# A change to a kernel

A Trainium2 kernel in raw Bass. Each change is traced through the code before it is run; then its result is given, and at the end why.

## The inputs

From the reference program:

~~~python
kernel_name = 'mk_cond_resid_d4_seqx_r4_8e9143'
~~~

The reference program's inputs, by name, type and shape:

~~~text
x: float32 [16, 256, 256]
itok_B_0_7: int32 [16]
condB_zX: float32 [16]
condB_zY: float32 [16]
condB_zR: float32 [16]
fside_BxSxS_0: float32 [16, 256, 256]
itok_B_18_1004: int32 [16]
itok_B_0_2: int32 [16]
L0_cond_weight: float32 [8, 256, 256]
L0_cond_bias: float32 [8, 256]
L2_cond_Wq: float32 [256, 256]
L2_cond_bq: float32 [256]
L2_cond_Wk: float32 [256, 256]
L2_cond_bk: float32 [256]
L2_cond_Wv: float32 [256, 256]
L2_cond_bv: float32 [256]
L2_cond_Wo: float32 [256, 256]
L2_cond_bo: float32 [256]
L2_cond_b_prev: float32 [1, 1, 256]
L2_cond_b_self: float32 [1, 1, 256]
L3_cond_wi: float32 [5, 256, 1024]
L3_cond_wo: float32 [5, 1024, 256]
L3_cond_swi: float32 [2, 256, 1024]
L3_cond_swo: float32 [2, 1024, 256]
L3_cond_g1: float32 [768, 256]
L3_cond_g2: float32 [256, 3]
~~~

## The kernel

This version passes the check below. Parts that the changes do not touch are left out, as marked.

~~~python
from contextlib import ExitStack
import numpy as np
import concourse.bass as bass
from concourse import mybir
ALU = mybir.AluOpType
ACT = mybir.ActivationFunctionType
F32 = mybir.dt.float32
F32R = mybir.dt.float32r
BF16 = mybir.dt.bfloat16
F16 = mybir.dt.float16
I32 = mybir.dt.int32
AX_X = mybir.AxisListType.X
P = 128
B = 16
S = 256
D = 256
C = D // P
H = 16
DH = D // H
SCALE = 1.0 / DH ** 0.5
HALF = H // 2
F = 1024
FC = F // P
NE = 3
CHOSEN = 2
STEPS = 4
LSTEPS = NE * STEPS
VW = 3 * DH + 1
ROWS_MAX = 3 * DH + 1
# ... lines 30 to 55 stand in the diff
        return
    eng.wait_ge(sem, value)
def build(nc, x, side, seq_len, subject, label, z, w0, b0, wqkvo, vecs, bv, wi, wo, swi, swo,
          g1, g2, consts, iota, out):
    with ExitStack() as ctx:
        def sb(name, shape, dt=F32):
            return ctx.enter_context(nc.sbuf_tensor(name, shape, dt))
        def bank(name):
            return ctx.enter_context(nc.psum_tensor(name, [P, 512], F32))
        def sem(name):
            return ctx.enter_context(nc.semaphore(name))
# ... lines 67 to 76 left out
        vec = sb("vec", [P, C, NVEC])
# ... lines 78 to 84 left out
        label_sb = sb("label_sb", [1, B], I32)
# ... lines 86 to 88 left out
        b0_sb = sb("b0_sb", [P, C])
        z_sb = sb("z_sb", [P, 3])
# ... lines 91 to 97 stand in the diff
        s_lo = sb("s_lo", [P, C, S], F32R)
        p_hi = sb("p_hi", [P, C, S], F32R)
        p_lo = sb("p_lo", [P, C, S], F32R)
# ... lines 101 to 108 stand in the diff
        x3_lo = sb("x3_lo", [P, C, S], F32R)
        q_rows = sb("q_rows", [P, HALF, S], F32R)
        k_rows = sb("k_rows", [P, HALF, S], F32R)
        v_self = sb("v_self", [P, C, D])
        v_cols = sb("v_cols", [P, C, H, VW], BF16)
        s_self = sb("s_self", [P, C, H])
        s_max = sb("s_max", [P, C, H])
# ... lines 116 to 128 stand in the diff
        mask_dram = nc.dram_tensor("mask_scratch", (B, S), F32R, kind="Internal").ap()
        front_bank = [bank("front0"), bank("front1")]
        pv_bank = [bank("pv0"), bank("pv1")]
# ... lines 132 to 138 left out
        rows_set = sem("rows_set")
# ... lines 140 to 145 left out
        filled = sem("filled")
        freed_act = sem("freed_act")
        freed_dve = sem("freed_dve")
        hi_done = sem("hi_done")
        x1_split = sem("x1_split")
        x2_split = sem("x2_split")
# ... lines 152 to 157 stand in the diff
        v_split = sem("v_split")
# ... lines 159 to 169 stand in the diff
        hid_filled = sem("hid_filled")
        hid_hi_done = sem("hid_hi_done")
# ... lines 172 to 177 left out
        logits_read = sem("logits_read")
        gate_exp = sem("gate_exp")
# ... lines 180 to 186 stand in the diff
            return t[:, :].rearrange("p (c t) -> p c t", c=C)
# ... lines 188 to 196 stand in the diff
            return w_in, w_out
        block = ctx.enter_context(nc.Block())
        @block.sync
        def _(sp):
            def load_x(b):
                sp.dma_start(x_nat[:, :, :], x[bass.ds(b, 1)].rearrange("o (n p) d -> p (o n) d", p=P)).then_inc(x_in, 16)
            def load_s(b):
                sp.dma_start(s_nat[:, :, :], side[bass.ds(b, 1)].rearrange("o (n p) d -> p (o n) d", p=P)).then_inc(s_in, 16)
            def chooser(row, b, count):
                return sp.value_load(row[0:1, bass.ds(b, 1)], min_val=0, max_val=count - 1)
# ... lines 207 to 211 left out
            def load_wi(kind):
                sp.dma_start(raw[:, :].rearrange("p (k f) -> p k f", k=C),
                             wi[bass.ds(kind, 1)].rearrange("o (k p) f -> p (o k) f", p=P)).then_inc(raw_in, 16)
            def load_wo(kind):
                sp.dma_start(raw[:, :].rearrange("p (f d) -> p f d", d=D),
                             wo[bass.ds(kind, 1)].rearrange("o (f p) d -> p (o f) d", p=P)).then_inc(raw_in, 16)
            def load_shared(n):
                if n % 2 == 0:
                    sp.dma_start(raw[:, :].rearrange("p (k f) -> p k f", k=C),
                                 swi[n // 2].rearrange("(k p) f -> p k f", p=P)).then_inc(raw_in, 16)
                else:
# ... lines 223 to 237 stand in the diff
                    load_w0(who)
                elif name == "sT":
                    wait_filled(sp, i, "sT")
                    load_s(nxt)
                    if first:
                        sp.wait_ge(w_split, 1)
# ... lines 244 to 261 stand in the diff
                    load_small(nxt, who)
                    wait_freed_dve(sp, i, "kp")
# ... lines 264 to 283 stand in the diff
                    load_wi(kind)
            def store(j):
                wait(sp, out_copied, C, j, C)
                sp.dma_start(out[bass.ds(j, 1)].rearrange("o (n p) d -> p (o n) d", p=P), out_nat[:, :, :]).then_inc(stored, 16)
            sp.dma_start(subject_sb[:, :], subject).then_inc(consts_in, 16)
            sp.dma_start(label_sb[:, :], label).then_inc(consts_in, 16)
# ... lines 290 to 299 left out
            sp.dma_start(e_out[:, 0, :, :].rearrange("p c t -> p (c t)"), consts[:, P:5 * P]).then_inc(consts_in, 16)
            sp.dma_start(head_ones[:, :], consts[:, 5 * P:5 * P + C * H]).then_inc(consts_in, 16)
            sp.dma_start(iota_sb[:, :], iota).then_inc(consts_in, 16)
            sp.dma_start(len_sb[:, :], seq_len).then_inc(consts_in, 16)
            sp.dma_start(bv_row[:, :], bv.to_broadcast([P, D])).then_inc(consts_in, 16)
# ... lines 305 to 307 left out
            sp.dma_start(mask_dram.bitcast(F32), mask_rows[:, :].bitcast(F32)).then_inc(stored, 16)
            sp.wait_ge(stored, 16)
# ... lines 310 to 315 stand in the diff
                for name in BOTH:
                    if name == "out1":
# ... lines 318 to 320 left out
            kind = chooser(label_sb, B - 1, wo.shape[0])
            wait(sp, w_split, 2, B - 1, 5)
            load_wo(kind)
            store(B - 1)
            sp.wait_ge(x_in, 16 * (B + 1))
# ... lines 326 to 330 left out
        def _(pe):
# ... lines 332 to 335 left out
            def linear(n):
                return (lin_hi[:, n, :].rearrange("p (k f) -> p k f", k=C),
                        lin_lo[:, n, :].rearrange("p (k f) -> p k f", k=C))
            def feature_major(psum, w, a_hi, a_lo):
                for c in range(C):
                    for k in range(C):
                        last = product(psum[:, c * S:(c + 1) * S], w[0][:, k, c * P:(c + 1) * P],
                                       w[1][:, k, c * P:(c + 1) * P], a_hi[:, k, :], a_lo[:, k, :], k == 0, k == C - 1)
                return last
# ... lines 345 to 350 left out
            def transposed(psum, src):
                for c in range(C):
                    for t in range(C):
                        last = nc.tensor.transpose(psum[:, c * S + t * P:c * S + (t + 1) * P],
                                                   src[:, t, c * P:(c + 1) * P], ident[:, :])
                return last
            def open_bank(i, name):
                u, turn = USE[name] - 2, i
                if u < 0:
                    u, turn = u + NU, i - 1
# ... lines 361 to 382 stand in the diff
                if name == "xT":
                    wait(pe, x_in, 16, i, 16)
# ... lines 385 to 399 left out
                elif name == "lap":
                    wait(pe, x1_split, 1, i, 1)
                    for c in range(C):
                        acc = psum[:, c * S:(c + 1) * S]
# ... lines 404 to 417 left out
                elif name == "kp":
                    wait(pe, x2_split, 1, i, 1)
                    last = feature_major(psum, linear(1), x_hi, x_lo)
                elif name == "vp":
                    last = token_major(psum, linear(2), x_hi, x_lo)
# ... lines 423 to 430 stand in the diff
                                                k_rows[at:at + ROWS_MAX, slot, :], start=True, stop=True)
                elif name == "mT":
                    wait(pe, max_done, 1, i, 1)
                    for t in range(C):
                        last = nc.tensor.transpose(psum[0:H, t * P:(t + 1) * P], s_max[:, t, :], ident[:, :])
# ... lines 436 to 455 stand in the diff
                if s == 0:
                    wait(pe, x3_split, 1, j, 1)
                    pe.wait_ge(w_split, 4)
                if s == CHOSEN * STEPS:
                    wait(pe, w_split, 2, j, 5)
                if s >= 2:
                    wait(pe, hid_split, LSTEPS, j, s - 1)
                psum = hid_bank[s % 2]
                for f in range(2):
                    at = (2 * (s % STEPS) + f) * P
# ... lines 466 to 469 left out
            def project(s, j):
                e = s // STEPS
                (_, hi), (_, lo) = expert_w(exp_hi, e), expert_w(exp_lo, e)
                wait(pe, hid_split, LSTEPS, j, s + 1)
                if s and s % STEPS == 0:
                    wait(pe, e_out_done, NE, j, e)
                if s == CHOSEN * STEPS:
                    wait(pe, w_split, 2, j, 6)
                for f in range(2):
                    n = 2 * (s % STEPS) + f
                    for c in range(C):
                        last = product(out_bank[c][:, 0:S], hi[:, n, c * P:(c + 1) * P], lo[:, n, c * P:(c + 1) * P],
# ... lines 482 to 489 stand in the diff
                        project(s - 1, j)
                elif name == "Lend":
                    project(LSTEPS - 1, j)
                elif name == "gate":
                    wait(pe, e_out_done, NE, j, NE)
                    for c in range(C):
                        for n in range(NE * C):
                            e = (CHOSEN, 0, 1)[n // C]
                            last = nc.tensor.matmul(out_bank[0][:, c:c + 1], gate1[:, n, c * P:(c + 1) * P],
                                                    e_out[:, e, n % C, 0:1], start=(n == 0), stop=(n == NE * C - 1))
                    last.then_inc(gate_done, 1)
                elif name == "logits":
                    wait(pe, gate_relu, 1, j, 1)
                    for c in range(C):
                        last = nc.tensor.matmul(out_bank[1][:, 0:3], gate_h[:, c, :], gate2[:, c, :],
                                                start=(c == 0), stop=(c == C - 1))
                    last.then_inc(logits_done, 1)
                elif name in ("out0", "out1"):
                    t = int(name[3])
                    if t == 0:
                        wait(pe, mixed, 1, j, 1)
                    wait(pe, hid_split, LSTEPS, j, LSTEPS - 1 + t)
                    for c in range(C):
                        last = nc.tensor.transpose(hid_bank[t][:, c * P:(c + 1) * P],
                                                   e_out[:, CHOSEN, c, t * P:(t + 1) * P], ident[:, :])
                    last.then_inc(hid_filled, 1)
            pe.wait_ge(lin_in, 64)
            pe.wait_ge(consts_in, 16 * 11)
            for c in range(C):
                for k in range(C):
                    at = k * D + c * P
                    nc.tensor.matmul(pv_bank[0][:, c:c + 1], raw[:, at:at + P], vec[:, k, B_SELF:B_SELF + 1],
                                     start=(k == 0), stop=(k == C - 1))
            for c in range(C):
                for k in range(C):
                    at = C * D + k * D + c * P
# ... lines 526 to 529 left out
            pe.wait_ge(lin_split, 1)
            for name in FRONT:
# ... lines 532 to 543 stand in the diff
                wait_filled(act, i, name)
                psum = chunked(front_psum(name))
                if bias is None:
                    last = nc.scalar.activation(dst[:, :, :], psum, ACT.Copy)
                else:
                    for c in range(C):
                        last = nc.scalar.activation(dst[:, c, :], psum[:, c, :], ACT.Identity, bias=bias[:, c:c + 1])
                last.then_inc(hi_done, 1)
            def front(name, i):
                if name == "xT":
                    wait_filled(act, i, name)
# ... lines 555 to 561 stand in the diff
                elif name == "ks":
                    wait_filled(act, i, name)
# ... lines 564 to 566 left out
                    last.then_inc(freed_act, 1)
# ... lines 568 to 574 stand in the diff
                    wait(act, pv_done, H, i - 1, H)
# ... lines 576 to 578 left out
                elif name == "mT":
                    wait(act, d_self_done, 1, i, 1)
                    nc.scalar.activation(p_self[:, :, :], d_self[:, :, :], ACT.Exp, scale=SCALE).then_inc(p_self_done, 1)
# ... lines 582 to 594 stand in the diff
            def keep_output(e, j):
                wait(act, step_done, LSTEPS, j, (e + 1) * STEPS)
# ... lines 597 to 604 stand in the diff
                        wait(act, step_done, LSTEPS, j, s - 1)
                    nc.scalar.activation(hid_hi[:, s % 2, :], hid_bank[s % 2][:, :], ACT.Relu).then_inc(hid_hi_done, 1)
                    if s and s % STEPS == 0:
                        keep_output(s // STEPS - 1, j)
                elif name == "Lend":
                    keep_output(NE - 1, j)
                elif name == "logits":
                    wait(act, logits_read, 1, j, 1)
                    nc.scalar.activation(gate_s[:, 4:7], gate_s[:, 1:4], ACT.Exp).then_inc(gate_exp, 1)
                elif name in ("out0", "out1"):
                    t = int(name[3])
                    wait(act, hid_filled, LSTEPS + C, j, LSTEPS + t + 1)
                    if t == 0:
                        wait(act, stored, 16, j, 16)
                    nc.scalar.activation(out_nat[:, t, :], hid_bank[t][:, 0:D], ACT.Copy).then_inc(out_copied, 1)
            act.wait_ge(consts_set, 4)
            act.wait_ge(rows_set, 3)
            for name in FRONT:
# ... lines 623 to 639 stand in the diff
        def _(dve):
            linked = {}
            def link(ins, sem_, per_turn, turn):
                linked[sem_] = linked.get(sem_, 0) + 1
                ins.then_inc(sem_, 1)
                wait(dve, sem_, per_turn, turn, linked[sem_])
            def lo_part(i, name, hi, lo, bias=None):
                wait(dve, hi_done, NHI, i, HI_OF[name])
                psum = chunked(front_psum(name))
                if bias is None:
                    return nc.vector.tensor_tensor(lo[:, :, :], psum, hi[:, :, :].bitcast(F32), ALU.subtract)
                for c in range(C):
                    last = nc.vector.scalar_tensor_tensor(lo[:, c, :], psum[:, c, :], bias[:, c:c + 1],
                                                          hi[:, c, :].bitcast(F32), ALU.add, ALU.subtract)
                return last
            def front(name, i):
                def linkf(ins):
                    link(ins, front_link, FRONT_LINKS, i)
                def split(src, hi, lo):
                    linkf(nc.vector.tensor_copy(hi[:, :, :], src[:, :, :]))
                    return nc.vector.tensor_tensor(lo[:, :, :], src[:, :, :], hi[:, :, :].bitcast(F32), ALU.subtract)
# ... lines 661 to 667 left out
                elif name == "x1":
# ... lines 669 to 673 left out
                    nc.vector.scalar_tensor_tensor(x1T[:, 1, :], psum[:, 1, :], b0_sb[:, 1:2], x1T[:, 1, :],
                                                   ALU.add, ALU.add).then_inc(freed_dve, 1)
                    wait_freed_dve(dve, i, name)
                    split(x1T, x_hi, x_lo).then_inc(x1_split, 1)
                    nc.vector.tensor_tensor(lapy[:, :, 1:S - 1], x1T[:, :, 0:S - 2], x1T[:, :, 2:S], ALU.add)
                    linkf(nc.vector.tensor_scalar(lapy[:, :, 0:S:S - 1], x1T[:, :, 1:S - 1:S - 3], 2.0, None, ALU.mult))
                    linkf(nc.vector.scalar_tensor_tensor(lapy[:, :, :], x1T[:, :, :], -2.0, lapy[:, :, :], ALU.mult, ALU.add))
                    linkf(nc.vector.tensor_scalar(react[:, :, :], x1T[:, :, :], z_neg[:, :], z_one[:, :], ALU.mult, ALU.add))
# ... lines 682 to 687 stand in the diff
                    for c in range(C):
# ... lines 689 to 700 stand in the diff
                        last = nc.vector.tensor_tensor(v_self[:, t, :], psum[:, t, :], bv_row[:, :], ALU.add)
                    last.then_inc(freed_dve, 1)
                elif name == "self":
                    wait_filled(dve, i, name)
                    nc.vector.tensor_copy(s_self[:, :, :], front_psum(name)[:, 0:C * H].rearrange("p (t h) -> p t h", h=H)
                                          ).then_inc(freed_dve, 1)
                elif name == "kp":
                    lo_part(i, name, p_hi, p_lo, ebias[:, 2, :]).then_inc(freed_dve, 1)
# ... lines 709 to 713 left out
                elif name[0] == "S":
                    h = int(name[1:])
                    wait_filled(dve, i, name)
                    nc.vector.tensor_reduce(s_max[:, :, h:h + 1], psum, AX_X, ALU.max).then_inc(freed_dve, 1)
# ... lines 718 to 723 left out
                elif name == "mT":
                    wait_filled(dve, i, name)
                    rows = front_psum(name)[0:H, 0:S]
# ... lines 727 to 734 stand in the diff
                    for t in range(C):
                        sums = pv_bank[t][:, 0:HALF * VW].rearrange("p (h w) -> p h w", w=VW)
                        nc.vector.tensor_reduce(att[:, t, HALF * DH * half:HALF * DH * (half + 1)].rearrange("p (h d) -> p h d", d=DH),
# ... lines 738 to 743 stand in the diff
                        sums = att[:, :, :].rearrange("p t (h d) -> p (t h) d", d=DH)
                        flat = [P, C * H, DH]
                        linkf(nc.vector.tensor_tensor(own, own, p_self[:, :, :].rearrange("p t h -> p (t h)").unsqueeze(2).to_broadcast(flat),
                                                      ALU.mult))
                        nc.vector.reciprocal(den[:, :, :], den[:, :, :])
# ... lines 749 to 768 stand in the diff
                                                   hid_hi[:, s % 2, :].bitcast(F32), ALU.max, ALU.subtract).then_inc(hid_split, 1)
                elif name == "gate":
                    wait(dve, gate_done, 1, j, 1)
                    nc.vector.tensor_scalar(gate_h[:, :, :], out_bank[0][:, 0:C].unsqueeze(2).to_broadcast([P, C, P]), 0.0, None,
                                            ALU.max).then_inc(gate_relu, 1)
                elif name == "logits":
                    wait(dve, logits_done, 1, j, 1)
                    linke(nc.vector.tensor_reduce(gate_s[:, 0:1], out_bank[1][:, 0:3], AX_X, ALU.max))
                    nc.vector.tensor_scalar(gate_s[:, 1:4], out_bank[1][:, 0:3], gate_s[:, 0:1], None, ALU.subtract
                                            ).then_inc(logits_read, 1)
                elif name == "mix":
                    wait(dve, gate_exp, 1, j, 1)
                    linke(nc.vector.tensor_reduce(gate_s[:, 7:8], gate_s[:, 4:7], AX_X, ALU.add))
                    linke(nc.vector.reciprocal(gate_s[:, 8:9], gate_s[:, 7:8]))
                    linke(nc.vector.tensor_scalar(gate_s[:, 9:12], gate_s[:, 4:7], gate_s[:, 8:9], None, ALU.mult))
                    y = e_out[:, CHOSEN, :, :]
                    linke(nc.vector.scalar_tensor_tensor(y, y, gate_s[:, 9:10], x3T[:, :, :], ALU.mult, ALU.add))
                    linke(nc.vector.scalar_tensor_tensor(y, e_out[:, 0, :, :], gate_s[:, 10:11], y, ALU.mult, ALU.add))
# ... lines 787 to 799 stand in the diff
            nc.vector.tensor_tensor(lin_lo[:, :, :].rearrange("p n f -> p (n f)"), raw[:, :],
                                    lin_hi[:, :, :].rearrange("p n f -> p (n f)").bitcast(F32), ALU.subtract).then_inc(lin_split, 1)
            dve.wait_ge(consts_in, 16 * 11)
            nc.vector.tensor_copy(lap_mats[:, :], e_out[:, 0, :, :].rearrange("p c t -> p (c t)")).then_inc(consts_set, 1)
            nc.vector.tensor_copy(len_f[:, :], len_sb[:, :]).then_inc(consts_set, 1)
            dve.wait_ge(consts_set, 3)
            nc.vector.tensor_scalar(mask_rows[:, :], iota_sb[:, :], len_f[:, :], MASKED, ALU.is_ge, ALU.mult).then_inc(mask_set, 1)
# ... lines 807 to 809 left out
            nc.vector.tensor_tensor(ebias[:, 2, :], pv_bank[0][:, 2:6:2], vec[:, :, BK], ALU.add).then_inc(consts_set, 1)
            dve.wait_ge(consts_set, 4)
# ... lines 812 to 818 stand in the diff
                pool.wait_ge(raw_in, 16 * (n + 1))
# ... lines 820 to 822 left out
                nc.gpsimd.tensor_tensor(exp_lo[:, n // 2, cols], raw[:, :], exp_hi[:, n // 2, cols].bitcast(F32),
                                        ALU.subtract).then_inc(w_split, 1)
            def split_chosen(n, j):
                wait(pool, chosen_hi, 2, j, n + 1)
                cols = slice(n * C * F, (n + 1) * C * F)
# ... lines 828 to 838 stand in the diff
                    for t in range(C):
                        v = v_prev[:, t, :].rearrange("p (h d) -> p h d", d=DH)
                        rest = v_rest[:, t, :].rearrange("p (h d) -> p h d", d=DH)
                        part = [v_cols[:, t, :, n * DH:(n + 1) * DH] for n in range(3)]
                        nc.gpsimd.tensor_tensor(part[1], v, part[0], ALU.subtract)
                        nc.gpsimd.tensor_tensor(rest, v, part[0], ALU.subtract).then_inc(v_link, 1)
# ... lines 845 to 849 left out
                elif name == "S8" and first:
# ... lines 851 to 859 stand in the diff
            pool.wait_ge(rows_set, 3)
            for name in FRONT:
# ... lines 862 to 866 left out
            split_chosen(1, B - 1)
def kernel(**inputs):
# ... lines 869 to 875 stand in the diff
                      a["L2_cond_Wo"][v_perm, :]])
# ... lines 877 to 880 left out
    lap = np.zeros((D, D), np.float32)
    for m in range(D):
        lap[m, m] = -2.0
        for k in (m - 1, m + 1):
            lap[k if 0 <= k < D else 2 * m - k, m] += 1.0
# ... lines 886 to 892 stand in the diff
    arrays = {
        "x": a["x"], "side": a["fside_BxSxS_0"], "seq_len": a["itok_B_18_1004"].reshape(B, 1),
# ... lines 895 to 907 left out
~~~

## The check

Each version is built for the chip and then run in the instruction-level simulator with its race detector on. The run must end, and the outputs must be finite and agree with the reference within bounds. A version can fail by a data race, a semaphore race, a deadlock, NaN or inf, wrong values, a read of memory that it has not written, or a refusal by the build. The simulator fills memory that was never written with NaN and refuses most reads of bytes that still belong to an earlier tile.

## Change 1, to the kernel above

~~~diff
--- before.py
+++ after.py
@@ -30,26 +30,33 @@
 ROWS_EXP = ROWS_MAX + 2
 MASKED = -1.0e30
 USES = (["xT", "wT", "sT", "x1", "ks", "q", "lap", "vs", "self", "kp", "vp"]
-        + [f"S{h}" for h in range(H)] + ["mT"] + [f"E{h}" for h in range(H)] + ["aT", "wo"])
+        + [f"S{h}" for h in range(H)] + ["mT"] + [f"E{h}" for h in range(H)])
 USE = {name: n for n, name in enumerate(USES)}
 NU = len(USES)
 assert NU % 2 == 0
 ACT_FREES = {"ks"} | {f"E{h}" for h in range(H)}
 N_ACT = [sum(x in ACT_FREES for x in USES[:u + 1]) for u in range(NU)]
-N_DVE = [u + 1 - N_ACT[u] for u in range(NU)]
-HI_OF = {name: n + 1 for n, name in enumerate(["xT", "wT", "sT", "q", "kp", "aT"])}
+def own_order(names):
+    return [x for name in names if name != "q" for x in ([name, "q"] if name == "lap" else [name])]
+DVE_ORDER = [x for x in own_order(USES) if x not in ACT_FREES]
+N_DVE = [DVE_ORDER.index(x) + 1 if x in DVE_ORDER else None for x in USES]
+DVE_USES = len(DVE_ORDER)
+HI_OF = {name: n + 1 for n, name in enumerate(["xT", "wT", "sT", "q", "kp"])}
 NHI = len(HI_OF)
-FRONT = (["xT", "wT", "sT", "x1", "ks", "q", "lap", "vs", "self", "kp", "vp"]
-         + [f"S{h}" for h in range(H)] + ["mT"] + [f"E{h}" for h in range(H)] + ["pvend", "aT", "wo"])
-EXPERTS = [f"L{s}" for s in range(LSTEPS)] + ["Lend", "gate", "logits", "mix", "out0", "out1"]
-AFTER = {"sT": ["L0"], "q": ["L1"], "vs": ["L2"], "self": ["L3"], "vp": ["L4"], "S5": ["L5"],
-         "S10": ["L6"], "S15": ["L7"], "mT": ["L8", "L9"], "E1": ["L10"], "E3": ["L11"],
-         "E5": ["Lend"], "E7": ["gate"], "E10": ["logits"], "E12": ["mix"], "E15": ["out0", "out1"]}
+FRONT = USES + ["pvend"]
+REST = ["aT", "wo"] + [f"L{s}" for s in range(LSTEPS)] + ["Lend", "gate", "logits", "mix", "out0", "out1"]
+AFTER = {"sT": ["aT"], "lap": ["wo"], "vp": ["L0", "L1"], "S3": ["L2"], "S7": ["L3"], "S11": ["L4"], "S15": ["L5"],
+         "mT": ["L6", "L7"], "E1": ["L8"], "E3": ["L9"], "E5": ["L10"], "E7": ["L11"], "E9": ["Lend"],
+         "E10": ["gate"], "E12": ["logits"], "E13": ["mix"], "pvend": ["out0", "out1"]}
 BOTH = [x for stage in FRONT for x in [stage] + AFTER.get(stage, [])]
-assert [x for x in BOTH if x in EXPERTS] == EXPERTS
+assert [x for x in BOTH if x in REST] == REST
+NPROB = 3
+DVE_LO = [h for h in range(H) if h % 2]
+N_LO_DVE = [sum(g in DVE_LO for g in range(h + 1)) for h in range(H)]
+N_LO_POOL = [h + 1 - N_LO_DVE[h] for h in range(H)]
 BQ, BK, BO, B_PREV, B_SELF, NVEC = range(6)
-FRONT_LINKS = 11
-EXPERT_LINKS = 6
+FRONT_LINKS = 10
+REST_LINKS = 8
 def wait(eng, sem, per_turn, turn, n):
     value = turn * per_turn + n
     if isinstance(value, int) and value <= 0:
@@ -91,7 +98,9 @@
         z_neg = sb("z_neg", [P, 1])
         z_one = sb("z_one", [P, 1])
         x1T = sb("x1T", [P, C, S])
-        att = x1T
+        att = sb("att", [P, C, D])
+        att_hi = sb("att_hi", [P, C, S], F32R)
+        att_lo = sb("att_lo", [P, C, S], F32R)
         x_hi = sb("x_hi", [P, C, S], F32R)
         x_lo = sb("x_lo", [P, C, S], F32R)
         s_hi = sb("s_hi", [P, C, S], F32R)
@@ -101,8 +110,7 @@
         ksT = sb("ksT", [P, C, S])
         lapy = sb("lapy", [P, C, S])
         v_prev = lapy
-        react = sb("react", [P, C, S])
-        v_rest = react
+        v_rest = x1T
         x2T = sb("x2T", [P, C, S])
         x3T = sb("x3T", [P, C, S])
         x3_hi = sb("x3_hi", [P, C, S], F32R)
@@ -116,13 +124,14 @@
         d_self = sb("d_self", [P, C, H])
         p_self = sb("p_self", [P, C, H])
         max_rows = sb("max_rows", [H, 2, S], F32R)
-        prob = sb("prob", [P, 2, 2 * S])
-        prob_hi = sb("prob_hi", [P, 2, 2 * S], F16)
-        prob_lo = sb("prob_lo", [P, 2, 2 * S], F16)
+        prob = sb("prob", [P, NPROB, 2 * S])
+        prob_hi = sb("prob_hi", [P, NPROB, 2 * S], F16)
+        prob_lo = sb("prob_lo", [P, NPROB, 2 * S], F16)
         den = sb("den", [P, C, H])
         hid_hi = sb("hid_hi", [P, 2, 2 * S], F32R)
         hid_lo = sb("hid_lo", [P, 2, 2 * S], F32R)
         e_out = sb("e_out", [P, NE, C, S])
+        react = e_out[:, 0, :, :]
         gate_h = sb("gate_h", [P, C, P])
         gate_s = sb("gate_s", [P, 12])
         out_nat = sb("out_nat", [P, C, D])
@@ -152,6 +161,7 @@
         x3_split = sem("x3_split")
         q_placed = sem("q_placed")
         k_placed = sem("k_placed")
+        mask_placed = sem("mask_placed")
         max_placed = sem("max_placed")
         v_hi = sem("v_hi")
         v_link = sem("v_link")
@@ -159,11 +169,16 @@
         max_done = sem("max_done")
         d_self_done = sem("d_self_done")
         p_self_done = sem("p_self_done")
-        prob_split = sem("prob_split")
+        prob_split_dve = sem("prob_split_dve")
+        prob_split_pool = sem("prob_split_pool")
         pv_done = sem("pv_done")
         pv_freed = sem("pv_freed")
         att_done = sem("att_done")
         front_link = sem("front_link")
+        att_turned = sem("att_turned")
+        att_hi_done = sem("att_hi_done")
+        att_split = sem("att_split")
+        wo_done = sem("wo_done")
         w_hi_done = sem("w_hi_done")
         w_split = sem("w_split")
         chosen_hi = sem("chosen_hi")
@@ -180,7 +195,7 @@
         mixed = sem("mixed")
         out_copied = sem("out_copied")
         stored = sem("stored")
-        expert_link = sem("expert_link")
+        rest_link = sem("rest_link")
         def front_psum(name):
             return front_bank[USE[name] % 2]
         def chunked(t):
@@ -188,9 +203,14 @@
         def wait_filled(eng, i, name):
             wait(eng, filled, NU, i, USE[name] + 1)
         def wait_freed_dve(eng, i, name):
-            wait(eng, freed_dve, N_DVE[-1], i, N_DVE[USE[name]])
+            wait(eng, freed_dve, DVE_USES, i, N_DVE[USE[name]])
         def wait_freed_act(eng, i, name):
             wait(eng, freed_act, N_ACT[-1], i, N_ACT[USE[name]])
+        def wait_prob_split(eng, i, h):
+            if h in DVE_LO:
+                wait(eng, prob_split_dve, N_LO_DVE[-1], i, N_LO_DVE[h])
+            elif h >= 0:
+                wait(eng, prob_split_pool, N_LO_POOL[-1], i, N_LO_POOL[h])
         def expert_w(part, e):
             w_in = part[:, e, 0:C * F].rearrange("p (k f) -> p k f", k=C)
             w_out = part[:, e, C * F:2 * C * F].rearrange("p (f d) -> p f d", d=D)
@@ -223,15 +243,19 @@
                     sp.dma_start(raw[:, :].rearrange("p (f d) -> p f d", d=D),
                                  swo[n // 2].rearrange("(f p) d -> p f d", p=P)).then_inc(raw_in, 16)
             def place(rows, part, first_row, done):
-                for c in range(C):
-                    for e in range(2):
-                        sp.dma_start(rows[64 * e + first_row:64 * e + first_row + DH, 4 * c:4 * c + 4, :].bitcast(F32),
-                                     part[64 * e:64 * e + 64, c, :].bitcast(F32)).then_inc(done, 16)
+                for e in range(2):
+                    sp.dma_start(rows[64 * e + first_row:64 * e + first_row + DH, :, :].bitcast(F32),
+                                 part[64 * e:64 * e + 64, :, :].bitcast(F32)).then_inc(done, 16)
             def stage(name, i, first):
                 nxt = (i + 1) % B
+                if name in REST:
+                    return
                 if name == "xT":
                     wait_filled(sp, i, "xT")
                     load_x(nxt)
+                    sp.dma_start(k_rows[3 * DH:64 + 3 * DH + 1:64, :, :].bitcast(F32),
+                                 mask_dram[bass.ds(i, 1), :].bitcast(F32).unsqueeze(1).to_broadcast([2, HALF, S])
+                                 ).then_inc(mask_placed, 16)
                 elif name == "wT":
                     who = chooser(subject_sb, nxt, w0.shape[0])
                     wait_filled(sp, i, "wT")
@@ -244,18 +268,12 @@
                         load_shared(1)
                 elif name == "q":
                     wait_freed_dve(sp, i, "q")
-                    if first:
-                        sp.wait_ge(rows_set, 2)
                     place(q_rows, p_hi, 0, q_placed)
                     place(q_rows, p_lo, DH, q_placed)
                     place(q_rows, p_hi, 2 * DH, q_placed)
                     if first:
                         sp.wait_ge(w_split, 2)
                         load_shared(2)
-                    else:
-                        kind = chooser(label_sb, i - 1, wo.shape[0])
-                        wait(sp, w_split, 2, i - 1, 5)
-                        load_wo(kind)
                 elif name == "kp":
                     who = chooser(subject_sb, nxt, w0.shape[0])
                     wait(sp, x2_split, 1, i, 1)
@@ -264,20 +282,19 @@
                     place(k_rows, p_hi, 0, k_placed)
                     place(k_rows, p_hi, DH, k_placed)
                     place(k_rows, p_lo, 2 * DH, k_placed)
-                    for e in range(2):
-                        sp.dma_start(k_rows[64 * e + 3 * DH:64 * e + 3 * DH + 1, :, :].bitcast(F32),
-                                     mask_dram[bass.ds(i, 1), :].bitcast(F32).unsqueeze(1).to_broadcast([1, HALF, S])
-                                     ).then_inc(k_placed, 16)
                 elif name == "vp" and first:
                     sp.wait_ge(w_split, 3)
                     load_shared(3)
+                elif name == "S1" and not first:
+                    kind = chooser(label_sb, i - 1, wo.shape[0])
+                    wait(sp, w_split, 2, i - 1, 5)
+                    load_wo(kind)
                 elif name == "mT":
                     wait_freed_dve(sp, i, "mT")
-                    for e in range(2):
-                        for j in range(2):
-                            row = 64 * e + ROWS_MAX + j
-                            sp.dma_start(q_rows[row:row + 1, :, :].bitcast(F32),
-                                         max_rows[HALF * e:HALF * e + HALF, j, :].bitcast(F32)).then_inc(max_placed, 16)
+                    for j in range(2):
+                        row = ROWS_MAX + j
+                        sp.dma_start(q_rows[row:64 + row + 1:64, :, :].bitcast(F32),
+                                     max_rows[:, j, :].bitcast(F32)).then_inc(max_placed, 16)
                 elif name == "E2":
                     kind = chooser(label_sb, i, wi.shape[0])
                     wait(sp, w_split, 2, i, 4)
@@ -310,6 +327,7 @@
             sp.wait_ge(lin_split, 1)
             sp.wait_ge(bias_done, 1)
             load_shared(0)
+            sp.wait_ge(rows_set, 2)
             for name in FRONT:
                 stage(name, 0, True)
             with sp.Fori(1, B) as i:
@@ -361,22 +379,22 @@
                 (wait_freed_act if USES[u] in ACT_FREES else wait_freed_dve)(pe, turn, USES[u])
                 return front_bank[USE[name] % 2]
             def attend(i, h):
-                wait(pe, prob_split, H, i, h + 1)
+                wait_prob_split(pe, i, h)
                 if h == 0:
                     wait(pe, v_split, 1, i, 1)
-                    wait(pe, pv_freed, 2, i - 1, 2)
                 if h == HALF:
                     wait(pe, pv_freed, 2, i, 1)
                 for t in range(C):
                     acc = pv_bank[t][:, (h % HALF) * VW:(h % HALF + 1) * VW]
                     for k in range(C):
                         at = k * S + t * P
-                        nc.tensor.matmul(acc, prob_hi[:, h % 2, at:at + P], v_cols[:, k, h, :], start=(k == 0), stop=False)
-                        last = nc.tensor.matmul(acc, prob_lo[:, h % 2, at:at + P], v_cols[:, k, h, :],
+                        nc.tensor.matmul(acc, prob_hi[:, h % NPROB, at:at + P], v_cols[:, k, h, :], start=(k == 0), stop=False)
+                        last = nc.tensor.matmul(acc, prob_lo[:, h % NPROB, at:at + P], v_cols[:, k, h, :],
                                                 start=False, stop=(k == C - 1))
                 last.then_inc(pv_done, 1)
             def front(name, i):
                 if name == "pvend":
+                    attend(i, H - 2)
                     attend(i, H - 1)
                     return
                 psum = open_bank(i, name)
@@ -423,8 +441,9 @@
                 elif name[0] == "S":
                     h = int(name[1:])
                     if h == 0:
-                        wait(pe, q_placed, 16 * 12, i, 16 * 12)
-                        wait(pe, k_placed, 16 * 14, i, 16 * 14)
+                        wait(pe, q_placed, 16 * 6, i, 16 * 6)
+                        wait(pe, k_placed, 16 * 6, i, 16 * 6)
+                        wait(pe, mask_placed, 16, i, 16)
                     at, slot = 64 * (h // HALF), h % HALF
                     for t in range(C):
                         last = nc.tensor.matmul(psum[:, t * S:(t + 1) * S], q_rows[at:at + ROWS_MAX, slot, t * P:(t + 1) * P],
@@ -436,20 +455,14 @@
                 elif name[0] == "E":
                     h = int(name[1:])
                     if h == 0:
-                        wait(pe, max_placed, 16 * 4, i, 16 * 4)
+                        wait(pe, max_placed, 16 * 2, i, 16 * 2)
                     at, slot = 64 * (h // HALF), h % HALF
                     for k in range(C):
                         last = nc.tensor.matmul(psum[:, k * S:(k + 1) * S], k_rows[at:at + ROWS_EXP, slot, k * P:(k + 1) * P],
                                                 q_rows[at:at + ROWS_EXP, slot, :], start=True, stop=True)
-                elif name == "aT":
-                    wait(pe, att_done, 1, i, 1)
-                    last = transposed(psum, att)
-                elif name == "wo":
-                    wait_freed_dve(pe, i, "aT")
-                    last = feature_major(psum, linear(3), s_hi, s_lo)
                 last.then_inc(filled, 1)
-                if name[0] == "E" and name != "E0":
-                    attend(i, int(name[1:]) - 1)
+                if name[0] == "E" and int(name[1:]) >= 2:
+                    attend(i, int(name[1:]) - 2)
             def hidden(s, j):
                 e = s // STEPS
                 (hi, _), (lo, _) = expert_w(exp_hi, e), expert_w(exp_lo, e)
@@ -482,8 +495,14 @@
                                        hid_hi[:, s % 2, f * S:(f + 1) * S], hid_lo[:, s % 2, f * S:(f + 1) * S],
                                        n == 0, n == FC - 1)
                 last.then_inc(step_done, 1)
-            def experts(name, j):
-                if name[1:].isdigit() and name[0] == "L":
+            def rest(name, j):
+                if name == "aT":
+                    wait(pe, att_done, 1, j, 1)
+                    transposed(pv_bank[0], att).then_inc(att_turned, 1)
+                elif name == "wo":
+                    wait(pe, att_split, 1, j, 1)
+                    feature_major(pv_bank[1], linear(3), att_hi, att_lo).then_inc(wo_done, 1)
+                elif name[1:].isdigit() and name[0] == "L":
                     s = int(name[1:])
                     hidden(s, j)
                     if s:
@@ -532,12 +551,12 @@
                 front(name, 0)
             with pe.Fori(1, B) as i:
                 for name in BOTH:
-                    if name in EXPERTS:
-                        experts(name, i - 1)
+                    if name in REST:
+                        rest(name, i - 1)
                     else:
                         front(name, i)
-            for name in EXPERTS:
-                experts(name, B - 1)
+            for name in REST:
+                rest(name, B - 1)
         @block.scalar
         def _(act):
             def round_hi(i, name, dst, bias=None):
@@ -555,7 +574,7 @@
                     nc.scalar.activation(x1T[:, :, :], chunked(front_psum(name)), ACT.Copy)
                     round_hi(i, name, x_hi)
                 elif name == "wT":
-                    wait(act, k_placed, 16 * 14, i - 1, 16 * 14)
+                    wait(act, k_placed, 16 * 6, i - 1, 16 * 6)
                     round_hi(i, name, p_hi)
                 elif name == "sT":
                     round_hi(i, name, s_hi)
@@ -568,7 +587,7 @@
                 elif name == "q":
                     round_hi(i, name, p_hi, ebias[:, 0, :])
                 elif name == "kp":
-                    wait(act, q_placed, 16 * 12, i, 16 * 12)
+                    wait(act, q_placed, 16 * 6, i, 16 * 6)
                     round_hi(i, name, p_hi, ebias[:, 2, :])
                 elif name == "vp":
                     wait_freed_dve(act, i, "vp")
@@ -582,13 +601,13 @@
                 elif name[0] == "E":
                     h = int(name[1:])
                     wait_filled(act, i, name)
-                    wait(act, prob_split, H, i, h - 1)
+                    if h >= NPROB:
+                        wait_prob_split(act, i, h - NPROB)
                     psum = front_psum(name)
-                    nc.scalar.activation(prob[:, h % 2, :], psum[:, :], ACT.Exp, scale=SCALE)
-                    wait(act, pv_done, H, i, h - 1)
-                    nc.scalar.activation(prob_hi[:, h % 2, :], psum[:, :], ACT.Exp, scale=SCALE).then_inc(freed_act, 1)
-                elif name == "aT":
-                    round_hi(i, name, s_hi)
+                    nc.scalar.activation(prob[:, h % NPROB, :], psum[:, :], ACT.Exp, scale=SCALE)
+                    if h >= NPROB:
+                        wait(act, pv_done, H, i, h - NPROB + 1)
+                    nc.scalar.activation(prob_hi[:, h % NPROB, :], psum[:, :], ACT.Exp, scale=SCALE).then_inc(freed_act, 1)
             def chosen_hi_part(n, j):
                 wait(act, raw_in, 32, j, 16 * (4 + n + 1))
                 nc.scalar.activation(exp_hi[:, CHOSEN, n * C * F:(n + 1) * C * F], raw[:, :], ACT.Copy).then_inc(chosen_hi, 1)
@@ -597,8 +616,11 @@
                 for c in range(C):
                     last = nc.scalar.activation(e_out[:, e, c, :], out_bank[c][:, 0:S], ACT.Copy)
                 last.then_inc(e_out_done, 1)
-            def experts(name, j):
-                if name[1:].isdigit() and name[0] == "L":
+            def rest(name, j):
+                if name == "aT":
+                    wait(act, att_turned, 1, j, 1)
+                    nc.scalar.activation(att_hi[:, :, :], chunked(pv_bank[0]), ACT.Copy).then_inc(att_hi_done, 1)
+                elif name[1:].isdigit() and name[0] == "L":
                     s = int(name[1:])
                     wait(act, hid_filled, LSTEPS + C, j, s + 1)
                     if s >= 2:
@@ -623,17 +645,17 @@
                 front(name, 0)
             with act.Fori(1, B) as i:
                 for name in BOTH:
-                    if name in EXPERTS:
-                        experts(name, i - 1)
+                    if name in REST:
+                        rest(name, i - 1)
                     else:
                         front(name, i)
-                    if name == "xT":
+                    if name == "vp":
                         chosen_hi_part(0, i - 1)
-                    elif name == "vs":
+                    elif name == "S12":
                         chosen_hi_part(1, i - 1)
             chosen_hi_part(0, B - 1)
-            for name in EXPERTS:
-                experts(name, B - 1)
+            for name in REST:
+                rest(name, B - 1)
                 if name == "L4":
                     chosen_hi_part(1, B - 1)
         @block.vector
@@ -682,6 +704,12 @@
                     linkf(nc.vector.tensor_tensor(react[:, :, :], react[:, :, :], x1T[:, :, :], ALU.mult))
                     linkf(nc.vector.scalar_tensor_tensor(react[:, :, :], lapy[:, :, :], z_sb[:, 1:2], react[:, :, :],
                                                          ALU.mult, ALU.add))
+                elif name == "lap":
+                    wait_filled(dve, i, name)
+                    nc.vector.scalar_tensor_tensor(x2T[:, :, :], psum, z_sb[:, 0:1], react[:, :, :],
+                                                   ALU.mult, ALU.add).then_inc(freed_dve, 1)
+                    wait_freed_dve(dve, i, name)
+                    split(x2T, x_hi, x_lo).then_inc(x2_split, 1)
                 elif name == "q":
                     lo_part(i, name, p_hi, p_lo, ebias[:, 0, :])
                     wait_freed_act(dve, i, "ks")
@@ -689,12 +717,6 @@
                         last = nc.vector.scalar_tensor_tensor(ksT[:, c, :], psum[:, c, :], ebias[:, 0, c:c + 1],
                                                               ksT[:, c, :], ALU.add, ALU.mult)
                     last.then_inc(freed_dve, 1)
-                elif name == "lap":
-                    wait_filled(dve, i, name)
-                    nc.vector.scalar_tensor_tensor(x2T[:, :, :], psum, z_sb[:, 0:1], react[:, :, :],
-                                                   ALU.mult, ALU.add).then_inc(freed_dve, 1)
-                    wait_freed_dve(dve, i, name)
-                    split(x2T, x_hi, x_lo).then_inc(x2_split, 1)
                 elif name == "vs":
                     wait_filled(dve, i, name)
                     for t in range(C):
@@ -727,8 +749,13 @@
                     linkf(nc.vector.tensor_scalar(max_rows[:, 0, :], rows, -1.0, None, ALU.mult))
                     nc.vector.scalar_tensor_tensor(max_rows[:, 1, :], rows, -1.0, max_rows[:, 0, :].bitcast(F32),
                                                    ALU.mult, ALU.subtract).then_inc(freed_dve, 1)
-                elif name in ("E8", "pvend"):
-                    half = 0 if name == "E8" else 1
+                if name[0] == "E" and int(name[1:]) in DVE_LO:
+                    h = int(name[1:])
+                    wait_freed_act(dve, i, name)
+                    nc.vector.tensor_tensor(prob_lo[:, h % NPROB, :], prob[:, h % NPROB, :], prob_hi[:, h % NPROB, :],
+                                            ALU.subtract).then_inc(prob_split_dve, 1)
+                if name in ("E9", "pvend"):
+                    half = 0 if name == "E9" else 1
                     wait(dve, pv_done, H, i, HALF * (half + 1))
                     wait(dve, p_self_done, 1, i, 1)
                     heads = slice(HALF * half, HALF * (half + 1))
@@ -738,6 +765,9 @@
                                                 sums[:, :, 0:3 * DH].rearrange("p h (g d) -> p h d g", g=3), AX_X, ALU.add)
                         last = nc.vector.tensor_tensor(den[:, t, heads], sums[:, :, 3 * DH], p_self[:, t, heads], ALU.add)
                     last.then_inc(pv_freed, 1)
+                    if half == 1:
+                        for c in range(C):
+                            nc.vector.tensor_scalar(x3T[:, c, :], x2T[:, c, :], vec[:, c, BO:BO + 1], None, ALU.add)
                     if half == 1:
                         wait(dve, pv_freed, 2, i, 2)
                         own = v_self[:, :, :].rearrange("p t (h d) -> p (t h) d", d=DH)
@@ -749,20 +779,19 @@
                         linkf(nc.vector.tensor_tensor(sums, sums, own, ALU.add))
                         nc.vector.tensor_tensor(sums, sums, den[:, :, :].rearrange("p t h -> p (t h)").unsqueeze(2).to_broadcast(flat),
                                                 ALU.mult).then_inc(att_done, 1)
-                elif name == "aT":
-                    lo_part(i, name, s_hi, s_lo).then_inc(freed_dve, 1)
+            def rest(name, j):
+                def linke(ins):
+                    link(ins, rest_link, REST_LINKS, j)
+                if name == "aT":
+                    wait(dve, att_hi_done, 1, j, 1)
+                    nc.vector.tensor_tensor(att_lo[:, :, :], chunked(pv_bank[0]), att_hi[:, :, :].bitcast(F32),
+                                            ALU.subtract).then_inc(att_split, 1)
                 elif name == "wo":
-                    wait_filled(dve, i, name)
-                    for c in range(C):
-                        last = nc.vector.scalar_tensor_tensor(x3T[:, c, :], psum[:, c, :], vec[:, c, BO:BO + 1], x2T[:, c, :],
-                                                              ALU.add, ALU.add)
-                    last.then_inc(freed_dve, 1)
-                    wait_freed_dve(dve, i, name)
-                    split(x3T, x3_hi, x3_lo).then_inc(x3_split, 1)
-            def experts(name, j):
-                def linke(ins):
-                    link(ins, expert_link, EXPERT_LINKS, j)
-                if name[1:].isdigit() and name[0] == "L":
+                    wait(dve, wo_done, 1, j, 1)
+                    linke(nc.vector.tensor_tensor(x3T[:, :, :], chunked(pv_bank[1]), x3T[:, :, :], ALU.add))
+                    linke(nc.vector.tensor_copy(x3_hi[:, :, :], x3T[:, :, :]))
+                    nc.vector.tensor_tensor(x3_lo[:, :, :], x3T[:, :, :], x3_hi[:, :, :].bitcast(F32), ALU.subtract).then_inc(x3_split, 1)
+                elif name[1:].isdigit() and name[0] == "L":
                     s = int(name[1:])
                     wait(dve, hid_hi_done, LSTEPS, j, s + 1)
                     nc.vector.scalar_tensor_tensor(hid_lo[:, s % 2, :], hid_bank[s % 2][:, :], 0.0,
@@ -787,13 +816,13 @@
                     nc.vector.scalar_tensor_tensor(y, e_out[:, 1, :, :], gate_s[:, 11:12], y, ALU.mult, ALU.add).then_inc(mixed, 1)
             def turn(names, i, j):
                 linked.clear()
-                for name in names:
-                    if name in EXPERTS:
-                        experts(name, j)
+                for name in own_order(names):
+                    if name in REST:
+                        rest(name, j)
                     else:
                         front(name, i)
                 assert linked.get(front_link, FRONT_LINKS) == FRONT_LINKS, linked
-                assert linked.get(expert_link, EXPERT_LINKS) == EXPERT_LINKS, linked
+                assert linked.get(rest_link, REST_LINKS) == REST_LINKS, linked
             dve.wait_ge(lin_in, 64)
             nc.vector.tensor_copy(lin_hi[:, :, :].rearrange("p n f -> p (n f)"), raw[:, :]).then_inc(consts_set, 1)
             dve.wait_ge(consts_set, 1)
@@ -812,7 +841,7 @@
             turn(FRONT, 0, None)
             with dve.Fori(1, B) as i:
                 turn(BOTH, i, i - 1)
-            turn(EXPERTS, None, B - 1)
+            turn(REST, None, B - 1)
         @block.gpsimd
         def _(pool):
             def split_shared(n):
@@ -828,11 +857,13 @@
                 nc.gpsimd.tensor_tensor(exp_lo[:, CHOSEN, cols], raw[:, :], exp_hi[:, CHOSEN, cols].bitcast(F32),
                                         ALU.subtract).then_inc(w_split, 1)
             def front(name, i, first):
+                if name[0] == "S" and name != "S8" and name != "S12":
+                    return
                 if first and name in ("xT", "sT"):
                     split_shared(("xT", "sT").index(name))
-                elif name == "xT":
+                elif name == "kp" and not first:
                     split_chosen(0, i - 1)
-                elif name == "q" and not first:
+                elif name == "S12" and not first:
                     split_chosen(1, i - 1)
                 elif name == "vp":
                     wait(pool, v_hi, 1, i, 1)
@@ -851,9 +882,10 @@
                     split_shared(3)
                 elif name[0] == "E":
                     h = int(name[1:])
-                    wait_freed_act(pool, i, name)
-                    nc.gpsimd.tensor_tensor(prob_lo[:, h % 2, :], prob[:, h % 2, :], prob_hi[:, h % 2, :],
-                                            ALU.subtract).then_inc(prob_split, 1)
+                    if h not in DVE_LO:
+                        wait_freed_act(pool, i, name)
+                        nc.gpsimd.tensor_tensor(prob_lo[:, h % NPROB, :], prob[:, h % NPROB, :], prob_hi[:, h % NPROB, :],
+                                                ALU.subtract).then_inc(prob_split_pool, 1)
             nc.gpsimd.memset(q_rows[:, :, :].bitcast(F32), 1.0).then_inc(rows_set, 1)
             nc.gpsimd.memset(k_rows[:, :, :].bitcast(F32), 1.0).then_inc(rows_set, 1)
             nc.gpsimd.memset(v_cols[:, :, :, :], 1.0).then_inc(rows_set, 1)
@@ -869,7 +901,7 @@
     import concourse.bacc as bacc
     from concourse.bass_utils import run_bass_kernel_spmd as run
     a = {k: np.ascontiguousarray(v) for k, v in inputs.items()}
-    order = [8 * c + 4 * e + n for e in range(2) for c in range(2) for n in range(4)]
+    order = [8 * c + 4 * e + n for e in range(2) for n in range(4) for c in range(2)]
     v_perm = np.array([h * DH + d for h in order for d in range(DH)])
     qk_perm = np.array([P * c + 64 * e + DH * n + d for c in range(2) for e in range(2) for d in range(DH) for n in range(4)])
     wqkvo = np.stack([a["L2_cond_Wq"][:, qk_perm], a["L2_cond_Wk"][:, qk_perm], a["L2_cond_Wv"][:, v_perm],
@@ -886,7 +918,7 @@
     ones = np.zeros((P, C, H), np.float32)
     for c in range(C):
         for m in range(P):
-            ones[m, c, (m // 64) * HALF + 4 * c + m % 4] = 1.0
+            ones[m, c, (m // 64) * HALF + 2 * (m % 4) + c] = 1.0
     consts = np.concatenate([np.eye(P, dtype=np.float32), lap[0:P, 0:P], lap[P:, P:], lap[P:, 0:P], lap[0:P, P:],
                              ones.reshape(P, C * H)], axis=1)
     iota = np.tile(np.arange(S, dtype=np.float32), (B, 1))
~~~

### Trace

1. The hunks, in order.
 - Name tables: aT and wo leave USES, NU becomes 44, DVE takes q after lap, `NPROB = 3`, REST replaces EXPERTS, link counts become 10 and 8.
 - SBUF: att, att_hi, att_lo are new; `v_rest = x1T`; `react = e_out[:, 0, :, :]`; prob, prob_hi, prob_lo get a third slot.
 - New semaphores: mask_placed, prob_split_dve/pool, att_turned, att_hi_done, att_split, wo_done, rest_link.
 - SP: place uses 2 DMAs instead of 4; the mask moves to xT, one DMA; load_wo moves to S1; max rows take 2 DMAs; the rows_set wait moves ahead.
 - PE: attend lags by two, pv_freed wait removed at h 0, aT and wo use pv_bank.
 - ACT, DVE, Pool: matching moves; odd prob_lo on DVE; x3T preset at pvend; split_chosen at kp and S12; Pool returns early on most S names.
 - Head order in `order` and `ones`.

2. Counts. USES is 11+16+1+16 = 44, even. DVE_ORDER is xT, wT, sT, x1, lap, q, vs, self, kp, vp, S0..S15, mT = 27, and DVE increments freed_dve in that order. ACT frees ks and 16 E, so 17. xT opens on USE 42 (E14) and wT on E15, both through wait_freed_act of turn i-1. FRONT links: x1 has 6, lap 1, mT 1, pvend 2: 10. REST links: wo 2, logits 1, mix 5: 8. HI_OF has 5 and round_hi runs five times. These agree.

3. Does q after lap on DVE break a consumer of ksT? PE self opens on lap, count 5, which no longer covers q. PE vs comes earlier and opens on q, count 6, so PE has already seen q. On the cycle side, PE fills q (bank of x1) and then lap (bank of ks, freed by ACT); neither needs DVE's q. Both close.

4. place: the source runs (p=4d+n, c, s), the destination (row d, slot, s), 32768 elements each; slot = 2n+c. `order` gives heads 8c+4e+n over e, n, c, the same slot. `ones` uses `2 * (m % 4) + c`. Three calls of two DMAs give 6, matching `16 * 6` on PE and ACT. Max rows: 16 source rows in order 8e+slot go to partitions 49 and 113, then 50 and 114; 2 DMAs match.

5. Mask: `k_rows[3 * DH:64 + 3 * DH + 1:64` is partitions 48 and 112. Could PE's E15 of the previous turn still read row 48? SP issues it after wait_filled xT of turn i, and the Trainium skill's page TensorE: Matmul & The Clock Gate says matmuls complete in program order, so that read is over. On turn 0 the memset of k_rows is behind `sp.wait_ge(rows_set, 2)`, and mask_dram behind the stored wait. Rows 0 to 47 belong to place, so nothing overlaps. S0 waits mask_placed 16i+16.

6. prob ring. ACT E_h writes prob slot h%3 after the split of h-3, and prob_hi after pv_done 16i+h-2, which is attend(h-3). PE does attend(h-3) right after E_{h-1}, so E3 needs attend(0), issued at E2: no cycle. For h<3 the waits are gone; ACT's vp keeps `wait(act, pv_done, H, i - 1, H)`, so all 16 attends, and hence all splits, of the former turn are over. prob_lo's writer waits freed_act of E_h, behind those waits. Counts: 8 odd on DVE, 8 even on Pool. Last trip: E15 waits the Pool split of 12 and pv_done 16i+13.

7. The half drain: DVE at E9 splits 9, then waits pv_done 16i+8, attend(7), which PE issues after E9 and which needs split 7, already done. attend(8) follows E10 and waits pv_freed 2i+1. pvend runs attends 14 and 15 before DVE waits for 16. This closes.

8. pv_bank reuse. Does attend(i,0) overwrite a bank DVE still reads for aT or wo? It waits v_split, which follows v_hi, ACT's freed_dve wait for vp, and so DVE's vp, which is after the linked wo. PE's L0 waits x3_split as well. aT itself waits att_done, behind both pv_freed reads. ACT reads bank 0, then att_hi_done lets DVE read it; there is no concurrent access.

9. att and x3T. att is next written at E9, after aT has passed PE, ACT and DVE. att_hi is rewritten after wo_done reaches ACT through x3_split and hid_filled. x3T is preset at pvend after mix at E13 has read the old value; wo adds the projection one turn later, after linked operations. x2T is not rewritten before lap.

10. react in e_out[0]. On turn 0 it held constants, but DVE waits consts_set >= 3 after copying lap_mats. Later, x1 writes it after mix (DVE, linked) and PE's gate (gate_done). ACT's keep_output(0) at L4 follows x3_split, which DVE raises after lap has completed. Ordered both ways.

11. v_rest in x1T. Pool writes it after v_hi, past x1's linked reads. ACT overwrites x1T at the next xT, having seen pv_done 16i+13, which needs v_split. Closed.

12. hid_bank: L0 after out0 of the former sample waits x3_split, which needs ACT's aT, queued after ACT's out1. Closed.

13. Chosen weights. wi loads at E2, ACT converts after vp, Pool at kp, w_split 2j+5; SP S1 then loads wo; both finish at S12; L8 at mT needs 2j+5. Pool blocked at kp waits only on ACT, and ACT's vp needs only DVE and the former turn. No cycle. The tail has the same order.

14. Pool's return on S names: visible S work is S8 (split_shared(3)) and S12, both exempt. The branch giving split_shared(2) is in omitted lines; if it sat on another S name, SP's `sp.wait_ge(w_split, 3)` would hang. The printed lines do not show it.

15. Space: +6 KiB att group, +4 KiB prob, -2 KiB react, net +8 KiB. Declarations are omitted, so no total forms; the visible large tensors leave it somewhat tight.

16. No fault follows from the printed lines. The riskiest access is the attend write to pv_bank after wo, closed by v_split behind DVE's vp. What remains is space and the hidden Pool branch, so the forecast is a pass.

Verdict before the run: it passes the check (chance of passing: 73 in 100).

### Result

The version passed the check.

## Why change 1 passed

A near version failed with a data race:

~~~text
RaceCondition: Single-core race (core 0)
READ(p_hi) without proper synchronization with prior op WRITE(p_hi) which is Activation instruction #7, but this READ is only synchronized with Activation instructions through #6. The current op is SDMA packets on HWDGE queue of SP (qSPDynamicHW) engines 0,1,2,3,4,5,6,7,8,9,10,11,12,13,14,15 (#27 on engine 0).
Prior Instruction I-2005 : ACT Activation wait:S[filled]>=6 out=[dt.float32r@p_hi_set:[[512, 128], [1, 256]]] in=[dt.float32@front1_set:[[512, 128], [1, 256]], dt.float32@ebias_set:[[6, 128], [1, 1]], 1, 0] func=ActivationFunctionType.Identity 
[cut]
~~~

From that version to this one:

~~~diff
--- before.py
+++ after.py
@@ -37,5 +37,9 @@
 ACT_FREES = {"ks"} | {f"E{h}" for h in range(H)}
 N_ACT = [sum(x in ACT_FREES for x in USES[:u + 1]) for u in range(NU)]
-N_DVE = [u + 1 - N_ACT[u] for u in range(NU)]
+def own_order(names):
+    return [x for name in names if name != "q" for x in ([name, "q"] if name == "lap" else [name])]
+DVE_ORDER = [x for x in own_order(USES) if x not in ACT_FREES]
+N_DVE = [DVE_ORDER.index(x) + 1 if x in DVE_ORDER else None for x in USES]
+DVE_USES = len(DVE_ORDER)
 HI_OF = {name: n + 1 for n, name in enumerate(["xT", "wT", "sT", "q", "kp"])}
 NHI = len(HI_OF)
@@ -200,5 +204,5 @@
             wait(eng, filled, NU, i, USE[name] + 1)
         def wait_freed_dve(eng, i, name):
-            wait(eng, freed_dve, N_DVE[-1], i, N_DVE[USE[name]])
+            wait(eng, freed_dve, DVE_USES, i, N_DVE[USE[name]])
         def wait_freed_act(eng, i, name):
             wait(eng, freed_act, N_ACT[-1], i, N_ACT[USE[name]])
@@ -811,6 +815,4 @@
                     linke(nc.vector.scalar_tensor_tensor(y, e_out[:, 0, :, :], gate_s[:, 10:11], y, ALU.mult, ALU.add))
                     nc.vector.scalar_tensor_tensor(y, e_out[:, 1, :, :], gate_s[:, 11:12], y, ALU.mult, ALU.add).then_inc(mixed, 1)
-            def own_order(names):
-                return [x for name in names if name != "q" for x in ([name, "q"] if name == "lap" else [name])]
             def turn(names, i, j):
                 linked.clear()
~~~

The riskiest point is `own_order`, which makes DVE run lap before q while PE still fills q first. `freed_dve` is a bare count, so each use's threshold must be its rank in DVE's own order. `N_DVE = [DVE_ORDER.index(x) + 1 if x in DVE_ORDER else None for x in USES]` gives that: lap 5, q 6.

The near version kept `N_DVE = [u + 1 - N_ACT[u] for u in range(NU)]`, which follows USES: q is index 5 with one ACT free before it, so 5, and lap 6. DVE's fifth increment was lap's, so SP's `wait_freed_dve(sp, i, "q")` could pass before q's split was done. `place(q_rows, p_hi, 0, q_placed)` could then read p_hi while ACT was still writing it. The message names this pair: an SP DMA reads p_hi against I-2005, an Identity activation with `wait:S[filled]>=6`, which is q (USE 5 + 1). Cover only through Activation #6 fits lap's chain, likely ending at ks, whose bank PE's lap reopens.

With q at 6, SP's wait needs DVE's last q operation, which follows `lo_part`'s wait on `hi_done`. The deciding rule comes from the code; the message confirms it.

On a chip. No chip run of this version is shown, and a pass in the simulator leaves that open.

The trace in hindsight. The forecast was right. Step 2 decided it: 27 entries with lap before q, incremented "in that order". Step 3 used the counts 5 and 6 for PE, but no step followed q's threshold to SP's `place` reading p_hi, the access that raced in the near version.

Step 13 is false in "L8 at mT needs 2j+5": `AFTER` puts L6 and L7 at mT and L8 at E1. The value 2j+5 is right, and the later place only eases the order.

Steps 14 and 15 rested on left-out lines; the pass settles the doubts about the hidden `split_shared(2)` branch and the space. Step 11 also leaned on unprinted v_split lines.

To carry over. When an engine's order of work is changed while others wait on its counting semaphore, recompute each wait's threshold from that engine's new order, and follow each threshold to every waiter, DMA queues included.
